# A change to a kernel

A Trainium2 kernel in raw Bass. Each change is traced through the code before it is run; then its result is given, and at the end why.

## The inputs

From the reference program:

~~~python
kernel_name = 'mk_prb_d2_jaxref_r4_862a79'
~~~

The reference program's inputs, by name, type and shape:

~~~text
L0_attn_x: float32 [2, 2048, 256]
L0_attn_Wqa: float32 [256, 64]
L0_attn_Wqb: float32 [64, 256]
L0_attn_Wkva: float32 [256, 32]
L0_attn_Wkvb: float32 [32, 128]
L0_attn_Wout: float32 [256, 256]
L0_attn_bout: float32 [256]
L0_ffn_Wg: float32 [256, 8]
L0_ffn_W_in: float32 [8, 256, 1024]
L0_ffn_W_out: float32 [8, 512, 256]
L1_attn_key_param: float32 [1, 32, 256]
L1_attn_Wq: float32 [256, 256]
L1_attn_bq: float32 [256]
L1_attn_Wk: float32 [256, 256]
L1_attn_bk: float32 [256]
L1_attn_Wv: float32 [256, 256]
L1_attn_bv: float32 [256]
L1_attn_Wo: float32 [256, 256]
L1_attn_bo: float32 [256]
L1_ffn_gate_w: float32 [8, 256]
L1_ffn_lb_bias: float32 [8]
L1_ffn_expert_gate_w: float32 [8, 128, 256]
L1_ffn_expert_up_w: float32 [8, 128, 256]
L1_ffn_expert_down_w: float32 [8, 256, 128]
L1_ffn_shared_gate_w: float32 [256, 256]
L1_ffn_shared_up_w: float32 [256, 256]
L1_ffn_shared_down_w: float32 [256, 256]
~~~

## The kernel

This version passes the check below. Parts that the changes do not touch are left out, as marked.

~~~python
from contextlib import ExitStack
import concourse.bass as bass
from concourse import mybir
F32 = mybir.dt.float32
F32R = mybir.dt.float32r
BF16 = mybir.dt.bfloat16
U32 = mybir.dt.uint32
ALU = mybir.AluOpType
ACT = mybir.ActivationFunctionType
AX = mybir.AxisListType
P = 128
B, S, E = 2, 2048, 256
NT = B * S
TILES = NT // P
EC = E // P
CH = 512
NCH = NT // CH
TPC = CH // P
H, KVH, D = 16, 4, 16
QL, KVL = 64, 32
NX, TOPK, F = 8, 2, 512
# ... lines 22 to 26 left out
LAT = QL + KVL
COMB = LAT + NX
NEG = -1.0e30
PARTS = 3
VW = 32
RUNS = ((0, 3), (3, 2), (5, 1))
STACK = 6 * D
HP = 2
HPAIRS = B * H // HP
TERMS = ((0, 0), (0, 1), (1, 0))
NQ = S // CH
QT = S // P
HEADS = B * H
def stack(d, q, k, n):
    head, cols = n % (H // HP) * HP, bass.ds(n // (H // HP) * S, S)
    for r, (g, m) in enumerate(RUNS):
        rows = slice(g * D, (g + m) * D)
        for h in range(HP):
            yield q[rows, h], d["q_parts"][0:m, bass.ds(head * D + h * D, D), cols].rearrange("a p n -> a p n")
        yield k[rows, :], d["k_parts"][r:r + 1, bass.ds(head // (H // KVH) * D, D), cols].to_broadcast([m, D, S])
def head_values(d, n):
    return d["v"][bass.ds(n // (H // HP) * NQ, NQ), bass.ds(n % (H // HP) // 2, 1)].rearrange("c o p n -> p (c o) n")
class Steps:
    def __init__(self, eng, sem):
        self.eng, self.sem, self.n = eng, sem, 0
    def did(self, ins):
        ins.then_inc(self.sem, 1)
        self.n += 1
    def all_done(self):
        self.eng.wait_ge(self.sem, self.n)
def latents(nc, d, s):
    with ExitStack() as ctx:
        def sb(name, shape, dt=F32):
            return ctx.enter_context(nc.sbuf_tensor(name, shape, dt))
        def pb(name, shape, dt=F32):
            return ctx.enter_context(nc.psum_tensor(name, shape, dt))
        def sem(name):
            return ctx.enter_context(nc.semaphore("lat_" + name))
        ident = s["ident"]
        logits = s["logits"]
        wcomb = sb("wcomb", [P, EC, COMB])
        wqb = sb("wqb", [QL, H * D])
        wqb_swap = sb("wqb_swap", [QL, H * D])
        wkvb = sb("wkvb", [LAT, KVH * D, 2])
        wk = sb("wk", [LAT, KVH * D])
        wk_swap = sb("wk_swap", [LAT, KVH * D])
# ... lines 73 to 79 stand in the diff
        var_eps = sb("var_eps", [P, TPC])
        std = sb("std", [P, TPC])
        rstd = sb("rstd", [P, TPC])
        xn = [sb(f"xn{u}", [P, TPC, E]) for u in range(2)]
        xnT = [sb(f"xnT{u}", [P, EC, CH]) for u in range(2)]
        comb = [sb(f"comb{u}", [COMB, CH]) for u in range(2)]
        by_cos = [sb(f"by_cos{k}", [P, CH]) for k in range(3)]
# ... lines 87 to 93 stand in the diff
        pR = [pb(f"pR{m}", [P, 2, CH]) for m in range(2)]
        pM = pb("pM", [P, 512])
        pV = pM[:, 0:TPC * KVH * D].rearrange("p (t n) -> p t n", t=TPC)
        pL = pT[:, 0, 0:TPC * NX].rearrange("p (t n) -> p t n", t=TPC)
        weights_in = sem("weights_in")
        tables_in = sem("tables_in")
        swapped = sem("swapped")
        x_in = [sem(f"x_in{u}") for u in range(2)]
        stats_ready = sem("stats_ready")
        var_ready = sem("var_ready")
        std_ready = sem("std_ready")
        rstd_ready = sem("rstd_ready")
        xn_ready = sem("xn_ready")
        xn_out = [sem(f"xn_out{u}") for u in range(2)]
        xnT_made = sem("xnT_made")
        xnT_ready = sem("xnT_ready")
        comb_made = sem("comb_made")
        comb_ready = sem("comb_ready")
        vl_made = sem("vl_made")
        vl_ready = sem("vl_ready")
        v_filled = sem("v_filled")
        ident_in = sem("ident_in")
        v_out = [sem(f"v_out{u}") for u in range(2)]
        pair_made = sem("pair_made")
        pair_used = sem("pair_used")
        rot_ready = sem("rot_ready")
        high_ready = sem("high_ready")
        rest_ready = sem("rest_ready")
        mid_ready = sem("mid_ready")
        low_ready = sem("low_ready")
        parts_out = [sem(f"parts_out{k}") for k in range(3)]
        PAIRS = 3
# ... lines 126 to 236 stand in the diff
                (wcomb[:, :, LAT:COMB], d["Wg"].rearrange("(k p) n -> p k n", p=P)),
                (wqb[:], d["Wqb"]),
                (wkvb[QL:LAT], d["Wkvb"].rearrange("k (n two) -> k n two", two=2)),
            ):
                act.dma_start(dst, src).then_inc(weights_in, 16)
            std_of(0)
            act.wait_ge(weights_in, 16 * 5)
            q_pair = wqb[:].rearrange("k (n two) -> k n two", two=2)
            q_swap = wqb_swap[:].rearrange("k (n two) -> k n two", two=2)
            k_pair = wkvb[QL:LAT, :, 0].rearrange("k (n two) -> k n two", two=2)
            k_swap = wk_swap[QL:LAT].rearrange("k (n two) -> k n two", two=2)
            for dst, src in (
                (q_swap[:, :, 0], q_pair[:, :, 1]), (q_swap[:, :, 1], q_pair[:, :, 0]),
                (k_swap[:, :, 0], k_pair[:, :, 1]), (k_swap[:, :, 1], k_pair[:, :, 0]),
                (wk[QL:LAT], wkvb[QL:LAT, :, 0]), (wv[QL:LAT], wkvb[QL:LAT, :, 1]),
# ... lines 252 to 377 stand in the diff
            return ctx.enter_context(nc.sbuf_tensor("at_" + name, shape, dt))
        def pb(name, shape, dt=F32):
            return ctx.enter_context(nc.psum_tensor("at_" + name, shape, dt))
        def sem(name):
            return ctx.enter_context(nc.semaphore("at_" + name))
        attn, ident = s["attn"], s["ident"]
        NA, NB, NE_ = 3, 3, 20
        MR = PARTS
        HALF_T = QT // 2
        QKS = STACK + MR
        q = [s["q0"]] + [sb(f"q{i}", [QKS, HP, S], BF16) for i in range(1, 3)]
        k = [s["k0"]] + [sb(f"k{i}", [QKS, S], BF16) for i in range(1, 3)]
        vs = [sb(f"v{i}", [P, NQ, TPC, VW]) for i in range(3)]
        identb = sb("identb", [P, P], BF16)
        blank = sb("blank", [P, VW])
        hide = sb("hide", [P, CH])
        junk = [sb(f"junk{i}", [P, CH], BF16) for i in range(4)]
        piece_max = sb("piece_max", [P, HP, QT, NQ])
        neg_max = sb("neg_max", [P, HP, QT])
        neg_rest = sb("neg_rest", [P, HP, QT])
        max_parts = sb("max_parts", [P, 2, HP, MR, HALF_T], BF16)
        max_rows = [sb(f"max_rows{i}", [HP * MR * HALF_T, P], BF16) for i in range(2)]
        wt = [sb(f"wt{i}", [P, CH]) for i in range(NE_)]
        raw = [sb(f"raw{i}", [P, CH]) for i in range(2)]
        xrow = [[sb(f"xrow{i}{k}", [P, E]) for k in range(2)] for i in range(2)]
        KT = TOPK * TILES
        regions = [s["down"][:].rearrange("p a b -> p (a b)"), s["to_scores"][:].rearrange("p a b -> p (a b)"),
# ... lines 405 to 413 left out
        logits, gates = s["logits"], s["gates"]
# ... lines 415 to 426 left out
        pA = [pb(f"A{i}", [P, CH]) for i in range(NA)]
        pB = [pb(f"B{i}", [P, CH]) for i in range(NB)]
        pO = [pb(f"O{i}", [P, CH]) for i in range(2)]
# ... lines 430 to 458 left out
        Bp = [(j, kt, max(0, kt - 4 * j) * P) for j in range(NQ) for kt in range(4 * j + 4)]
# ... lines 460 to 462 left out
        END = [sum(1 for b in Bp if b[0] <= j) for j in range(NQ)]
# ... lines 464 to 479 left out
        def wait(eng, sm, v):
            if not isinstance(v, int) or v > 0:
                eng.wait_ge(sm, v)
# ... lines 483 to 486 left out
        def _(sp):
            sp.dma_start(hide[:], d["c_hide"]).then_inc(consts_in, 16)
            def load(n):
                wait(sp, wt_used, PER_B * (n - 2))
                for dst, src in stack(d, q[n % 3], k[n % 3], n):
                    sp.dma_start(dst, src).then_inc(heads_in[n % 3], 16)
                sp.dma_start(vs[n % 3][:].rearrange("p c t n -> p c (t n)"), head_values(d, n)).then_inc(heads_in[n % 3], 16)
            def max_store(n, half, copied):
                sp.wait_ge(a_used, copied)
                for h in range(HP):
                    rows = q[n % 3][STACK:QKS, h, half * S // 2:(half + 1) * S // 2]
                    sp.dma_start(rows.rearrange("a (t n) -> a t n", n=P),
                                 max_rows[half][h * MR * HALF_T:(h + 1) * MR * HALF_T, :]).then_inc(max_in[half], 16)
            sp.dma_start(vs[0][:].rearrange("p c t n -> p c (t n)"), head_values(d, 0)).then_inc(first_values, 16)
            load(1)
# ... lines 502 to 504 left out
            for n in range(HPAIRS):
                last = n == HPAIRS - 1
                max_store(n, 1, PER_A * HPAIRS + 2 if last else PER_A * (n + 1) + M1_SLOT + 2)
                if n + 2 < HPAIRS:
                    load(n + 2)
# ... lines 510 to 512 left out
        def _(pool):
# ... lines 514 to 522 left out
            def fetch(n):
                for w in range(2):
# ... lines 525 to 527 left out
                    pool.dma_start(xrow[n % 2][w][:], d["xn"][t * P:(t + 1) * P]).then_inc(xrow_in[n % 2], 16)
            def dispatch(n):
                pool.wait_ge(xrow_in[n % 2], 32 * (n // 2 + 1))
                for w in range(2):
                    for c in (2 * n + w, TILES + 2 * n + w):
                        pool.indirect_dma_start(
                            out=d["buf"], out_offset=bass.IndirectOffsetOnAxis(ap=s["slot_put"][:, c:c + 1], axis=0),
# ... lines 535 to 570 left out
        def _(act):
            def raw_copy(n, j):
                G = NQ * n + j
                act.wait_ge(wt_used, PER_B * n + HP * END[j])
                wait(act, oT_made, G - 1)
                act.copy(raw[j % 2][:], pO[j % 2][:]).then_inc(o_ready, 1)
            def round_(n, u, first):
                for p in range(NPC):
                    j, kt, q0 = Bp[p]
                    for h in range(HP):
# ... lines 581 to 583 left out
                        act.activation(wt[(HP * p + h) % NE_][:, q0:CH], pB_of(p, h, u)[:, q0:CH], ACT.Exp,
                                       scale=D ** -0.5).then_inc(wt_ready, 1)
                    for jj in range(NQ):
                        late = jj == NQ - 1
# ... lines 588 to 600 left out
            with act.Fori(1, HPAIRS // 2) as j:
                for u in range(2):
                    round_(2 * j + u, u, False)
            raw_copy(HPAIRS - 1, NQ - 1)
        @block.tensor
        def _(pe):
# ... lines 607 to 619 left out
            def piece_b(n, u, p, h):
# ... lines 621 to 627 left out
                pe.matmul(pB_of(p, h, u)[:, q0:CH], k[n % 3][:, kt * P:(kt + 1) * P],
                          q[n % 3][:, h, j * CH + q0:(j + 1) * CH], start=True, stop=True).then_inc(b_made, 1)
            def values(n, p4):
                pe.wait_ge(wt_ready, PER_B * n + HP * (p4 + VG))
                wait(pe, hidden, PER_D * n + DIAG[p4 + VG])
                j = Bp[p4][0]
                if Bp[p4][1] == 0:
                    wait(pe, o_kept, NQ * n + j - 1)
                for p in range(p4, p4 + VG):
                    kt, q0 = Bp[p][1:]
                    for h in range(HP):
                        rows = slice(VW * (2 * h + kt % 2), VW * (2 * h + kt % 2 + 1))
                        late = kt == 1 and q0 > 0
                        if late:
                            pe.matmul(pO[j % 2][rows, 0:q0], blank[:], wt[(HP * p4 + h) % NE_][:, 0:q0],
                                      start=True, stop=False)
                        pe.matmul(pO[j % 2][rows, q0:CH], vs[n % 3][:, kt // TPC, kt % TPC, :],
                                  wt[(HP * p + h) % NE_][:, q0:CH], start=kt < 2 and not late,
                                  stop=kt >= 4 * j + 2).then_inc(wt_used, 1)
            def turn(n, j):
                G = NQ * n + j
                pe.wait_ge(o_ready, G + 1)
                for t in range(TPC):
                    ins = pe.transpose(pX_of(j)[:, t, :], raw[j % 2][:, t * P:(t + 1) * P], ident[:])
                ins.then_inc(oT_made, 1)
# ... lines 653 to 686 left out
            for p in range(NPC):
                for h in range(HP):
                    piece_a(0, p, h)
                if p == M1_AT:
                    pe.wait_ge(a_made, M1_SLOT)
                    pe.sem_inc(a_made, 2)
# ... lines 693 to 703 left out
        def _(dve):
            dve.memset(blank[:], 0.0).then_inc(filled, 1)
            dve.memset(piece_max[:], NEG).then_inc(filled, 1)
            dve.tensor_copy(identb[:], ident[:]).then_inc(filled, 1)
# ... lines 708 to 711 left out
            def choose(p):
                if p < TILES // 2:
                    for t in (2 * p, 2 * p + 1):
                        dve.max(top[:, t], logits[:, t]).then_inc(route_step, 1)
                elif p < TILES:
                    dve.wait_ge(route_step, 2 * (p - TILES // 2) + 2)
                    for t in (2 * p - TILES, 2 * p - TILES + 1):
                        dve.max_index(top_at[:, t], top[:, t], logits[:, t]).then_inc(route_step, 1)
                elif p == 32:
                    dve.tensor_tensor(shifted, logits[:], over_experts(top[:, :, 0]), ALU.subtract).then_inc(route_step, 1)
# ... lines 722 to 736 left out
            def place(p):
# ... lines 738 to 742 left out
                elif COUNT_AT < p <= COUNT_AT + NX:
# ... lines 744 to 746 left out
                    dve.tensor_tensor_scan(by_expert(run_count)[:, :, e], ones, by_expert(tile_count)[:, :, e],
                                           0.0, ALU.mult, ALU.add).then_inc(route_step, 1)
# ... lines 749 to 754 left out
                elif p == 23:
                    dve.wait_ge(route_step, 81)
                    dve.tensor_tensor(run_count, tile_before, chosen, ALU.mult).then_inc(route_step, 1)
# ... lines 758 to 760 left out
                elif p == 25:
                    dve.wait_ge(route_step, 83)
                    dve.tensor_scalar(within, loc, float(CAP), None, ALU.is_lt).then_inc(route_step, 1)
                    dve.tensor_scalar(drop, loc, float(CAP), FAR, ALU.is_ge, ALU.mult).then_inc(route_step, 1)
                    dve.scalar_tensor_tensor(slot, expert.rearrange("p k t -> p (k t)"), float(CAP), loc,
                                             ALU.mult, ALU.add).then_inc(route_step, 1)
# ... lines 767 to 780 left out
                elif p == 31:
                    dve.wait_ge(route_step, 92)
                    for k in range(TOPK):
                        dve.tensor_tensor(prob[:, k], top_shift[:, k], inv, ALU.mult).then_inc(route_step, 1)
                elif p == 32:
                    dve.wait_ge(route_step, 94)
                    dve.tensor_tensor(kept, prob.rearrange("p k t -> p (k t)"), within, ALU.mult).then_inc(route_step, 1)
# ... lines 788 to 796 left out
                elif p == 36:
                    dve.wait_ge(route_step, 98)
                    for k in range(TOPK):
                        dve.tensor_tensor(gates[:, k], kept[:, k * TILES:(k + 1) * TILES], inv_denom,
                                          ALU.mult).then_inc(route_step, 1)
# ... lines 802 to 837 left out
            def keep(n, j):
                dve.wait_ge(oT_made, NQ * n + j + 1)
                dst = attn[:, n // (H // HP) * QT + j * TPC:n // (H // HP) * QT + (j + 1) * TPC,
                           n % (H // HP) * HP:n % (H // HP) * HP + HP, :]
                src = pX_of(j).rearrange("p t (h a n) -> p t h n a", h=HP, n=VW)[:, :, :, 0:D + 1, :]
                dve.tensor_reduce(dst, src, AX.X, ALU.add).then_inc(o_kept, 1)
# ... lines 844 to 868 left out
            for p in range(NPC):
                for h in range(HP):
                    maximum(0, p, h)
                if p == M1_AT:
                    dve.wait_ge(a_used, M1_SLOT)
                    dve.sem_inc(a_used, 2)
# ... lines 875 to 881 left out
def layer1_weights(nc, d, s):
    with ExitStack() as ctx:
        def sb(name, shape, dt=F32):
            return ctx.enter_context(nc.sbuf_tensor("lw_" + name, shape, dt))
        def pb(name, shape, dt=F32):
            return ctx.enter_context(nc.psum_tensor("lw_" + name, shape, dt))
        def sem(name):
            return ctx.enter_context(nc.semaphore("lw_" + name))
        ident = s["ident"]
# ... lines 891 to 898 left out
        wv = sb("wv", [P, EC, E])
# ... lines 900 to 920 left out
        turned = sem("turned")
# ... lines 922 to 939 left out
        def _(sp):
# ... lines 941 to 946 left out
            ):
                sp.dma_start(dst, src, allow_slow_non_contiguous=True).then_inc(small_in, 16)
            for e in range(MLPS):
                i = e % NW
                if e >= NW:
                    sp.wait_ge(turned, 2 * (e - NW + 1))
                if e < NX:
                    gate, up, down = d["expert_gate_w"][e], d["expert_up_w"][e], d["expert_down_w"][e]
                else:
                    part = slice((e - NX) * I1, (e - NX + 1) * I1)
                    gate, up, down = d["shared_gate_w"][part], d["shared_up_w"][part], d["shared_down_w"][:, part]
                sp.dma_start(gate_n[i][:], gate).then_inc(mlp_in[i], 16)
                sp.dma_start(up_n[i][:], up).then_inc(mlp_in[i], 16)
                sp.dma_start(down_n[i][:], halves(down)).then_inc(mlp_in[i], 16)
        @block.tensor
        def _(pe):
            st = Steps(pe, pe_step)
            def mlp(e):
# ... lines 965 to 969 left out
                for k in range(EC):
                    cols = slice(k * P, (k + 1) * P)
                    pe.transpose(pG[b][:, k, :], gate_n[i][:, cols], ident[:])
                    ins = pe.transpose(pG[b][:, EC + k, :], up_n[i][:, cols], ident[:])
                ins.then_inc(turned, 1)
                for k in range(EC):
                    ins = pe.transpose(pD[b][:, k, :], down_n[i][:, k, :], ident[:])
                ins.then_inc(turned, 1)
# ... lines 978 to 1019 left out
        def _(act):
            for e in range(MLPS):
                act.wait_ge(turned, 2 * e + 2)
                act.copy(s["gate_up0"][:, e], pG[e % 2][:]).then_inc(kept, 1)
                act.copy(s["down"][:, e], pD[e % 2][:].rearrange("p k n -> p (k n)")).then_inc(kept, 1)
        @block.gpsimd
        def _(pool):
            pool.memset(s["unsel"][:], 0.0).then_inc(neg_made, 1)
            for g in range(NQ):
                pool.wait_ge(neg_made, g + 1)
                rows = slice(32 * g, 32 * g + NX)
                pool.tensor_scalar(s["neg_rows"][:, g], ident[:, rows].unsqueeze(2).to_broadcast([P, NX, P]), NEG, None,
                                   ALU.mult).then_inc(neg_made, 1)
        @block.vector
        def _(dve):
            st = Steps(dve, dve_step)
            def low(e):
                dve.wait_ge(kept, 2 * e + 1)
                dve.tensor_tensor(s["gate_up1"][:, e], pG[e % 2][:], s["gate_up0"][:, e].bitcast(F32),
                                  ALU.subtract).then_inc(low_kept, 1)
# ... lines 1040 to 1063 left out
            st.did(dve.tensor_tensor(s["values"][:], values4[:].rearrange("p (g n) -> p g n", g=4),
                                     diag_v[:].rearrange("p a n -> p (a n)").unsqueeze(1).to_broadcast([P, 4, 4 * D]),
                                     ALU.mult))
# ... lines 1067 to 1079 left out
def experts(nc, d, s):
    with ExitStack() as ctx:
        def sb(name, shape, dt=F32):
            return ctx.enter_context(nc.sbuf_tensor("ex_" + name, shape, dt))
        def pb(name, shape, dt=F32):
            return ctx.enter_context(nc.psum_tensor("ex_" + name, shape, dt))
        def sem(name):
            return ctx.enter_context(nc.semaphore("ex_" + name))
# ... lines 1088 to 1092 left out
        ident = s["ident"]
# ... lines 1094 to 1125 left out
        def one(ap, m):
            return ap[bass.ds(m, 1)].rearrange("o p t e -> (o p) t e")
        def wait(eng, sm, v):
            if not isinstance(v, int) or v > 0:
                eng.wait_ge(sm, v)
# ... lines 1131 to 1142 left out
        ROUNDS = NX // 2
# ... lines 1144 to 1151 left out
        def _(sp):
            def weights(e):
                wait(sp, w_low, CUTS * e)
                sp.dma_start(raw_in[:], one(win, e)).then_inc(w_loaded, 16)
                sp.dma_start(raw_out[:], one(wout, e)).then_inc(w_loaded, 16)
            def rows(m, i):
                wait(sp, xT_made, m - 1)
                sp.dma_start(x[i][:], one(rows_in, m)).then_inc(x_loaded[i], 16)
# ... lines 1160 to 1173 left out
        def _(pe):
            def turn(m, i):
                pe.wait_ge(x_loaded[i], 16 * (m // 2 + 1))
                wait(pe, xT_low, m)
                for t in range(RT):
                    for k in range(EC):
                        ins = pe.transpose(pXT[:, k, t * P:(t + 1) * P], x[i][:, t, k * P:(k + 1) * P], ident[:])
                ins.then_inc(xT_made, 1)
            def hidden(m, i, w, f):
                wait(pe, h_ready, FC * m + f - 3)
                for a in range(2):
                    terms = [(k, *q) for k in range(EC) for q in TERMS]
                    for n, (k, wq, xq) in enumerate(terms):
                        cols = slice(a * F + f * P, a * F + (f + 1) * P)
# ... lines 1188 to 1228 left out
        def _(act):
# ... lines 1230 to 1232 left out
            def high(m, i, f):
                act.wait_ge(h_ready, FC * m + f + 1)
                act.copy(hT[i][0][:, f, :], h[i][:, f, :]).then_inc(h_high, 1)
# ... lines 1236 to 1246 left out
            def cut(e, w, q):
                raw, parts = pieces(w)[q][0], pieces(w)[q][1:]
# ... lines 1249 to 1278 left out
        def _(dve):
# ... lines 1280 to 1282 left out
            def cut(e, w, q):
                raw, high, low = pieces(w)[q]
# ... lines 1285 to 1305 left out
def mixing(nc, d, s):
    with ExitStack() as ctx:
        def sb(name, shape, dt=F32):
            return ctx.enter_context(nc.sbuf_tensor("mx_" + name, shape, dt))
        def pb(name, shape, dt=F32):
            return ctx.enter_context(nc.psum_tensor("mx_" + name, shape, dt))
        def sem(name):
            return ctx.enter_context(nc.semaphore("mx_" + name))
        ident = s["ident"]
# ... lines 1315 to 1318 left out
        at = [sb(f"at{u}", [P, 2, E]) for u in range(2)]
# ... lines 1320 to 1326 left out
        stats = sb("stats", [P, 2, 6])
        carrier = sb("carrier", [P, 1])
        mean_var = sb("mean_var", [P, 2, 2])
        var_eps = sb("var_eps", [P, 2])
        std = sb("std", [P, 2])
        rstd = sb("rstd", [P, 2])
        over_sum = sb("over_sum", [P, TILES, H])
        xn = [sb(f"xn{u}", [P, 2, E]) for u in range(2)]
        xnT = [sb(f"xnT{u}", [P, EC, 2 * P]) for u in range(2)]
        pA = [pb(f"A{u}", [P, EC, 2 * P]) for u in range(2)]
        pW = [pb(f"W{u}", [P, 2, E]) for u in range(2)]
        pT = [pb(f"T{u}", [P, EC, 2 * P]) for u in range(2)]
        pL = [pb(f"L{u}", [P, 2, NX]) for u in range(2)]
        consts_in = sem("consts_in")
        x_in = [sem(f"x_in{u}") for u in range(2)]
# ... lines 1342 to 1348 left out
        sums = sem("sums")
# ... lines 1350 to 1353 left out
        xnT_made = sem("xnT_made")
        xnT_ready = sem("xnT_ready")
# ... lines 1356 to 1358 left out
        STEPS = TILES // 2
        ROUNDS = STEPS // 2
        x_rows = d["x"].rearrange("b (t w p) e -> (b t) p w e", p=P, w=2)
        xb_rows = d["x1b"].rearrange("(t w p) e -> t p w e", p=P, w=2)
        def wait(eng, sm, v):
            if not isinstance(v, int) or v > 0:
                eng.wait_ge(sm, v)
        def one(ap, t):
            return ap[bass.ds(t, 1)].rearrange("o p w e -> (o p) w e")
        def rounds(eng, tile):
            for t in range(2):
                tile(t, t)
            with eng.Fori(1, ROUNDS) as j:
                for u in range(2):
                    tile(2 * j + u, u)
# ... lines 1374 to 1447 left out
        def _(act):
            def turned(t, u):
                act.wait_ge(aT_made, t + 1)
                wait(act, w_made, t - 1)
                act.copy(aT[u][:], pA[u][:]).then_inc(aT_ready, 1)
            def rest(t, u):
# ... lines 1454 to 1460 left out
                dst = d["x1nT"][:, :, bass.ds(t * 2 * P, 2 * P)].rearrange("k p n -> p k n")
# ... lines 1462 to 1479 left out
        def _(dve):
# ... lines 1481 to 1530 left out
            def logits(t, u):
                dve.wait_ge(logits_made, t + 1)
                dve.tensor_copy(s["logits"][:, bass.ds(2 * t, 2), :], pL[u][:]).then_inc(logits_ready, 1)
# ... lines 1534 to 1552 left out
def weighting(nc, d, s):
    with ExitStack() as ctx:
        def sb(name, shape, dt=F32):
            return ctx.enter_context(nc.sbuf_tensor("wg_" + name, shape, dt))
        def sem(name):
            return ctx.enter_context(nc.semaphore("wg_" + name))
# ... lines 1559 to 1567 left out
        both = sb("both", [P, TILES])
# ... lines 1569 to 1574 left out
        sums = sb("sums", [P, 2, NX])
# ... lines 1576 to 1589 left out
        after = {}
# ... lines 1591 to 1596 left out
        def _(sp):
# ... lines 1598 to 1600 left out
            for b in range(B):
                cols = slice(b * S, (b + 1) * S)
# ... lines 1603 to 1610 left out
            st.did(dve.tensor_tensor(biased[:], s["logits"][:], over_tiles(bias[:]), ALU.add))
# ... lines 1612 to 1657 left out
                dve.tensor_scalar(s["down"][:, e], s["down"][:, e], mean[:, e:e + 1], None, ALU.mult).then_inc(dve_scaled, 1)
        @block.scalar
        def _(act):
# ... lines 1661 to 1664 left out
            for t in range(TILES):
                c = t // TPC
                rows = slice(32 * (c % NQ), 32 * (c % NQ) + NX)
                cols = slice((c // NQ * TPC + t % TPC) * P, (c // NQ * TPC + t % TPC + 1) * P)
# ... lines 1669 to 1684 left out
def layer1(nc, d, s):
    with ExitStack() as ctx:
        def sb(name, shape, dt=F32):
            return ctx.enter_context(nc.sbuf_tensor("l1_" + name, shape, dt))
        def pb(name, shape, dt=F32):
            return ctx.enter_context(nc.psum_tensor("l1_" + name, shape, dt))
        def sem(name):
            return ctx.enter_context(nc.semaphore("l1_" + name))
        ident = s["ident"]
# ... lines 1694 to 1756 left out
        def wait(eng, sm, v):
            if v > 0:
                eng.wait_ge(sm, v)
        block = ctx.enter_context(nc.Block())
        @block.sync
        def _(sp):
            sp.dma_start(z[1][:].rearrange("p t n -> p (t n)"), d["c_seg"]).then_inc(consts_in, 16)
            sp.dma_start(inv_k[:], d["c_inv_k"]).then_inc(consts_in, 16)
            def load(c):
# ... lines 1766 to 1776 left out
        def _(pe):
            def scores(c, t):
# ... lines 1779 to 1782 left out
                for k in range(EC):
                    cols = xT[:, k, c // NQ * S:(c // NQ + 1) * S].rearrange("p (r j) -> p j r", j=QT)
# ... lines 1785 to 1787 left out
            def turn(c, t):
                if t == 0:
                    pe.wait_ge(over_ready, c + 1)
                    pe.wait_ge(z_ready, TPC * min(NCH, c + 2))
                wait(pe, wT_ready, TPC * c + t)
                for g in range(4):
                    ins = pe.transpose(pZ[:, g * P:(g + 1) * P], z[c % 2][:, t, g * P:(g + 1) * P], ident[:])
                ins.then_inc(wT_made, 1)
# ... lines 1796 to 1824 left out
            def down(c, i):
# ... lines 1826 to 1852 left out
        def _(act):
            def turned(c, t):
                act.wait_ge(wT_made, TPC * c + t + 1)
                wait(act, ao_made, TPC * c + t - 1)
                act.activation(wT[t % 2][:].rearrange("p g n -> p (g n)"), pZ[:], ACT.Relu).then_inc(wT_ready, 1)
# ... lines 1858 to 1885 left out
        def _(dve):
# ... lines 1887 to 1891 left out
            def sort(c, step):
# ... lines 1893 to 1898 left out
                low, high = sv[:, :, 0:half], sv[:, :, half:size]
# ... lines 1900 to 1933 left out
            def low(c):
                dve.wait_ge(x_high, c + 1)
                wait(dve, up_made, MLPS * (c - 1))
                dve.tensor_tensor(xp[c % 2][:, 1], xT[:, :, c * CH:(c + 1) * CH], xp[c % 2][:, 0].bitcast(F32),
                                  ALU.subtract).then_inc(x_low, 1)
            def result(c):
                dve.wait_ge(base_in[c % 2], 16 * (c // 2 + 1))
                dve.wait_ge(down_made, MLPS * (c + 1))
                for q in range(PD):
                    rows = sumy[c % 2][:, 2 * q:2 * q + 2, :]
# ... lines 1944 to 1965 left out
def finish(nc, d, s):
    with ExitStack() as ctx:
        def sb(name, shape, dt=F32):
            return ctx.enter_context(nc.sbuf_tensor("fi_" + name, shape, dt))
        def pb(name, shape, dt=F32):
            return ctx.enter_context(nc.psum_tensor("fi_" + name, shape, dt))
        def sem(name):
            return ctx.enter_context(nc.semaphore("fi_" + name))
        ident = s["ident"]
# ... lines 1975 to 1979 left out
        pT = [pb(f"T{u}", [P, EC, 2 * P]) for u in range(2)]
# ... lines 1981 to 1989 left out
        STEPS = TILES // 2
        ROUNDS = STEPS // 2
        part_rows = d["partial"].rearrange("(t w p) e -> t p w e", p=P, w=2)
        out_rows = d["out"].rearrange("b (t w p) e -> (b t) p w e", p=P, w=2)
        def wait(eng, sm, v):
            if not isinstance(v, int) or v > 0:
                eng.wait_ge(sm, v)
        def one(ap, t):
            return ap[bass.ds(t, 1)].rearrange("o p w e -> (o p) w e")
# ... lines 1999 to 2018 left out
            def turn(t, u):
                pe.wait_ge(head_ready, t + 1)
                wait(pe, hT_ready, t - 1)
                for k in range(EC):
                    for w in range(2):
                        ins = pe.transpose(pT[u][:, k, w * P:(w + 1) * P], head[u][:, w, k * P:(k + 1) * P], ident[:])
                ins.then_inc(hT_made, 1)
# ... lines 2026 to 2044 left out
            def copy(t, u):
                act.wait_ge(hT_made, t + 1)
                wait(act, o_made, t - 1)
                act.copy(hT[u][:], pT[u][:]).then_inc(hT_ready, 1)
# ... lines 2049 to 2133 left out
    at = np.arange(P)
# ... lines 2135 to 2166 left out
~~~

## The check

Each version is built for the chip and then run in the instruction-level simulator with its race detector on. The run must end, and the outputs must be finite and agree with the reference within bounds. A version can fail by a data race, a semaphore race, a deadlock, NaN or inf, wrong values, a read of memory that it has not written, or a refusal by the build. The simulator fills memory that was never written with NaN and refuses most reads of bytes that still belong to an earlier tile.

## Change 1, to the kernel above

~~~diff
--- before.py
+++ after.py
@@ -73,7 +73,7 @@
         wv = sb("wv", [LAT, KVH * D])
         cos = sb("cos", [P, S])
         sin = sb("sin", [P, S])
-        x = [sb(f"x{u}", [P, TPC, E]) for u in range(2)]
+        x = [s["down"][:, u * TPC:(u + 1) * TPC] for u in range(2)]
         stats = sb("stats", [P, TPC, 6])
         carrier = sb("carrier", [P, 1])
         mean_var = sb("mean_var", [P, TPC, 2])
@@ -87,7 +87,7 @@
         by_sin = [sb(f"by_sin{k}", [P, CH]) for k in range(3)]
         rot = [sb(f"rot{k}", [P, CH]) for k in range(3)]
         rest = [sb(f"rest{k}", [P, CH]) for k in range(3)]
-        parts = [sb(f"parts{k}", [P, PARTS, CH], BF16) for k in range(3)]
+        parts = [[sb(f"parts{k}{u}", [P, PARTS, CH], BF16) for u in range(2)] for k in range(3)]
         vtok = [sb(f"vtok{u}", [P, KVH, TPC, VW]) for u in range(2)]
         pT = pb("pT", [P, EC, CH])
         pC = pb("pC", [COMB, CH])
@@ -126,111 +126,108 @@
         ROUNDS = NCH // 2
         x_rows = d["x"].rearrange("b (c t p) e -> (b c) p t e", t=TPC, p=P)
         xn_rows = d["xn"].rearrange("(c t p) e -> c p t e", t=TPC, p=P)
-        def one(ap, c):
-            return ap[bass.ds(c, 1)].rearrange("o p t e -> (o p) t e")
-        def rounds(eng, chunk):
-            with eng.Fori(0, ROUNDS - 2) as j:
-                for u in range(2):
-                    chunk(2 * j + u, u, 4)
-            for c in range(NCH - 4, NCH):
-                chunk(c, c % 2, NCH - 1 - c)
+        def wait(eng, sm, v):
+            if v > 0:
+                eng.wait_ge(sm, v)
         def rows_of(k):
             return P if k < 2 else KVH * D
         block = ctx.enter_context(nc.Block())
         @block.sync
         def _(sp):
-            sp.dma_start(x[0][:], x_rows[0]).then_inc(x_in[0], 16)
+            sp.dma_start(x[0], x_rows[0]).then_inc(x_in[0], 16)
             sp.dma_start(ident[:], d["c_ident"]).then_inc(ident_in, 16)
-            sp.dma_start(x[1][:], x_rows[1]).then_inc(x_in[1], 16)
+            sp.dma_start(x[1], x_rows[1]).then_inc(x_in[1], 16)
             sp.dma_start(cos[:], d["c_cos"]).then_inc(tables_in, 16)
             sp.dma_start(sin[:], d["c_sin"]).then_inc(tables_in, 16)
-            for u in range(2):
-                sp.sem_inc(xn_out[u], 16)
-                sp.sem_inc(v_out[u], 16)
-            for k in range(PAIRS):
-                sp.sem_inc(parts_out[k], 16)
-            def xn_store(c, u, load):
+            def xn_store(c):
+                u = c % 2
                 sp.wait_ge(xn_ready, 4 * c + 4)
-                if load:
-                    sp.dma_start(x[u][:], one(x_rows, c + 2)).then_inc(x_in[u], 16)
-                sp.dma_start(one(xn_rows, c), xn[u][:]).then_inc(xn_out[u], 16)
-            def chunk(c, u, behind):
-                if behind >= 2:
-                    xn_store(c + 2, u, behind == 4)
-                sp.wait_ge(vl_ready, 2 * c + 4)
-                sp.dma_start(d["v"][bass.ds(c, 1)].rearrange("o h p n -> p (o h) n"),
+                if c + 2 < NCH:
+                    sp.dma_start(x[u], x_rows[c + 2]).then_inc(x_in[u], 16)
+                sp.dma_start(xn_rows[c], xn[u][:]).then_inc(xn_out[u], 16)
+            def v_store(c):
+                u = c % 2
+                sp.wait_ge(vl_ready, 2 * c + 2)
+                sp.dma_start(d["v"][c].rearrange("h p n -> p h n"),
                              vtok[u][:].rearrange("p h t n -> p h (t n)")).then_inc(v_out[u], 16)
-                for k in range(PAIRS):
-                    sp.wait_ge(low_ready, PAIRS * c + k + 1)
-                    dst = d["q_parts"][:, k * P:(k + 1) * P] if k < 2 else d["k_parts"]
-                    sp.dma_start(dst[:, :, bass.ds(c * CH, CH)].rearrange("a p n -> p a n"),
-                                 parts[k][0:rows_of(k)]).then_inc(parts_out[k], 16)
-                if isinstance(c, int) and c < NCH - 1:
-                    first_heads(c - NQ)
+            def parts_store(c, k):
+                sp.wait_ge(low_ready, PAIRS * c + k + 1)
+                dst = d["q_parts"][:, k * P:(k + 1) * P] if k < 2 else d["k_parts"]
+                sp.dma_start(dst[:, :, c * CH:(c + 1) * CH].rearrange("a p n -> p a n"),
+                             parts[k][c % 2][0:rows_of(k)]).then_inc(parts_out[c % 2], 16)
             def first_heads(r):
-                for k in range(PAIRS):
-                    sp.wait_ge(parts_out[k], 16 * (NQ + 1))
+                for u in range(2):
+                    sp.wait_ge(parts_out[u], 16 * PAIRS * NQ // 2)
                 for i, (dst, src) in enumerate(stack(d, s["q0"], s["k0"], 0)):
                     if i // (HP + 1) == r:
                         sp.dma_start(dst, src).then_inc(s["heads_in"][0], 16)
             for c in range(2):
-                xn_store(c, c, True)
-            rounds(sp, chunk)
+                xn_store(c)
+            for c in range(NCH):
+                parts_store(c, 0)
+                v_store(c)
+                if c + 2 < NCH:
+                    xn_store(c + 2)
+                for k in range(1, PAIRS):
+                    parts_store(c, k)
+                if NQ <= c < NCH - 1:
+                    first_heads(c - NQ)
             for u in range(2):
-                sp.wait_ge(xn_out[u], 16 * (ROUNDS + 1))
-                sp.wait_ge(v_out[u], 16 * (ROUNDS + 1))
-            for k in range(PAIRS):
-                sp.wait_ge(parts_out[k], 16 * (NCH + 1))
+                sp.wait_ge(xn_out[u], 16 * ROUNDS)
+                sp.wait_ge(v_out[u], 16 * ROUNDS)
+                sp.wait_ge(parts_out[u], 16 * PAIRS * ROUNDS)
         @block.gpsimd
         def _(pool):
             def turned(c, k):
-                pool.wait_ge(pair_used, 2 * (PAIRS * c + k) + 6)
+                pool.wait_ge(pair_used, 2 * (PAIRS * c + k) + 2)
+                wait(pool, high_ready, PAIRS * (c - 1) + k + 1)
                 rows = rows_of(k)
                 pool.tensor_tensor(rot[k][0:rows], by_cos[k][0:rows], by_sin[k][0:rows], ALU.add).then_inc(rot_ready, 1)
             def left(c, k):
                 pool.wait_ge(high_ready, PAIRS * c + k + 1)
+                wait(pool, low_ready, PAIRS * (c - 1) + k + 1)
                 rows = rows_of(k)
-                pool.tensor_tensor(rest[k][0:rows], rot[k][0:rows], parts[k][0:rows, 0],
+                pool.tensor_tensor(rest[k][0:rows], rot[k][0:rows], parts[k][c % 2][0:rows, 0],
                                    ALU.subtract).then_inc(rest_ready, 1)
-            def chunk(c, u, behind):
+            for c in range(NCH):
                 turned(c, 0)
-                for k in range(1, PAIRS):
-                    turned(c, k)
-                    left(c, k - 1)
-                left(c, PAIRS - 1)
-            rounds(pool, chunk)
+                left(c, 0)
+                turned(c, 1)
+                turned(c, 2)
+                left(c, 1)
+                left(c, 2)
         @block.scalar
         def _(act):
             def std_of(c):
                 act.wait_ge(var_ready, 5 * c + 5)
                 act.activation(std[:], var_eps[:], ACT.Sqrt).then_inc(std_ready, 1)
-            def xnT_copy(c, u):
+            def xnT_copy(c):
                 act.wait_ge(xnT_made, c + 1)
-                act.copy(xnT[u][:, 0], pT[:, 0]).then_inc(xnT_ready, 1)
-                act.copy(xnT[u][:, 1], pT[:, 1]).then_inc(xnT_ready, 1)
-            def comb_copy(c, u):
+                for k in range(EC):
+                    act.copy(xnT[c % 2][:, k], pT[:, k]).then_inc(xnT_ready, 1)
+            def comb_copy(c):
                 act.wait_ge(comb_made, c + 1)
-                act.copy(comb[u][:], pC[:]).then_inc(comb_ready, 1)
+                act.copy(comb[c % 2][:], pC[:]).then_inc(comb_ready, 1)
             def high(c, k):
                 act.wait_ge(rot_ready, PAIRS * c + k + 1)
-                act.wait_ge(parts_out[k], 16 * (c + 1))
-                act.copy(parts[k][0:rows_of(k), 0], rot[k][0:rows_of(k)]).then_inc(high_ready, 1)
+                wait(act, parts_out[c % 2], 16 * PAIRS * (c // 2))
+                act.copy(parts[k][c % 2][0:rows_of(k), 0], rot[k][0:rows_of(k)]).then_inc(high_ready, 1)
             def mid(c, k):
                 act.wait_ge(rest_ready, PAIRS * c + k + 1)
-                act.copy(parts[k][0:rows_of(k), 1], rest[k][0:rows_of(k)]).then_inc(mid_ready, 1)
-            def chunk(c, u, behind):
+                act.copy(parts[k][c % 2][0:rows_of(k), 1], rest[k][0:rows_of(k)]).then_inc(mid_ready, 1)
+            def chunk(c):
+                if c + 1 < NCH:
+                    xnT_copy(c + 1)
                 high(c, 0)
-                if behind:
-                    xnT_copy(c + 1, 1 - u)
+                mid(c, 0)
                 high(c, 1)
-                mid(c, 0)
-                if behind:
-                    comb_copy(c + 1, 1 - u)
+                if c + 1 < NCH:
+                    comb_copy(c + 1)
                 high(c, 2)
+                if c + 2 < NCH:
+                    std_of(c + 2)
                 mid(c, 1)
-                if behind >= 2:
-                    std_of(c + 2)
-                mid(c, PAIRS - 1)
+                mid(c, 2)
             for dst, src in (
                 (wcomb[:, :, 0:QL], d["Wqa"].rearrange("(k p) n -> p k n", p=P)),
                 (wcomb[:, :, QL:LAT], d["Wkva"].rearrange("(k p) n -> p k n", p=P)),
@@ -252,126 +249,125 @@
             ):
                 act.copy(dst, src).then_inc(swapped, 1)
             std_of(1)
-            xnT_copy(0, 0)
-            comb_copy(0, 0)
-            rounds(act, chunk)
+            xnT_copy(0)
+            comb_copy(0)
+            for c in range(NCH):
+                chunk(c)
         @block.tensor
         def _(pe):
-            def turn(c, u):
+            def turn(c):
                 pe.wait_ge(xn_ready, 4 * c + 4)
-                pe.wait_ge(xnT_ready, 2 * c + 2)
-                if not isinstance(c, int) or c:
-                    pe.wait_ge(vl_ready, 2 * c)
+                wait(pe, xnT_ready, 2 * c)
+                wait(pe, vl_ready, 2 * (c - 1))
                 for t in range(TPC):
                     for k in range(EC):
-                        ins = pe.transpose(pT[:, k, t * P:(t + 1) * P], xn[u][:, t, k * P:(k + 1) * P], ident[:])
+                        ins = pe.transpose(pT[:, k, t * P:(t + 1) * P], xn[c % 2][:, t, k * P:(k + 1) * P], ident[:])
                 ins.then_inc(xnT_made, 1)
-            def combined(c, u):
-                pe.wait_ge(xnT_ready, 2 * c + 4)
-                pe.wait_ge(comb_ready, c + 1)
+            def combined(c):
+                pe.wait_ge(xnT_ready, 2 * c + 2)
+                wait(pe, comb_ready, c)
                 for k in range(EC):
-                    ins = pe.matmul(pC[:], wcomb[:, k, :], xnT[u][:, k, :], start=(k == 0), stop=(k == EC - 1))
+                    ins = pe.matmul(pC[:], wcomb[:, k, :], xnT[c % 2][:, k, :], start=(k == 0), stop=(k == EC - 1))
                 ins.then_inc(comb_made, 1)
-            def pair(c, u, k):
-                n, m = PAIRS * c + k, (PAIRS * u + k) % 2
-                pe.wait_ge(pair_used, 2 * n + 2)
+            def pair(c, k):
+                n = PAIRS * c + k
+                wait(pe, pair_used, 2 * n - 2)
                 for a in range(2):
                     w = (wqb, wqb_swap)[a][:, k * P:(k + 1) * P] if k < 2 else (wk, wk_swap)[a][QL:LAT]
                     rows = slice(0, QL) if k < 2 else slice(QL, LAT)
-                    ins = pe.matmul(pR[m][0:rows_of(k), a], w, comb[u][rows, :], start=True, stop=True)
+                    ins = pe.matmul(pR[n % 2][0:rows_of(k), a], w, comb[c % 2][rows, :], start=True, stop=True)
                 ins.then_inc(pair_made, 1)
-            def v_and_logits(c, u):
-                pe.wait_ge(vl_ready, 2 * c + 2)
+            def v_and_logits(c):
+                wait(pe, vl_ready, 2 * c)
                 for t in range(TPC):
-                    pe.matmul(pV[:, t, :], comb[u][QL:LAT, t * P:(t + 1) * P], wv[QL:LAT, :], start=True, stop=True)
+                    pe.matmul(pV[:, t, :], comb[c % 2][QL:LAT, t * P:(t + 1) * P], wv[QL:LAT, :], start=True, stop=True)
                 for t in range(TPC):
                     cols = slice(t * P, (t + 1) * P)
-                    ins = pe.transpose(pL[:, t, :], comb[u][LAT:COMB, cols], ident[LAT:COMB, LAT:COMB])
+                    ins = pe.transpose(pL[:, t, :], comb[c % 2][LAT:COMB, cols], ident[LAT:COMB, LAT:COMB])
                 ins.then_inc(vl_made, 1)
-            def chunk(c, u, behind):
-                pe.wait_ge(comb_ready, c + 2)
-                pair(c, u, 0)
-                pair(c, u, 1)
-                if behind:
-                    turn(c + 1, 1 - u)
-                pair(c, u, 2)
-                if behind:
-                    combined(c + 1, 1 - u)
-                v_and_logits(c, u)
-            pe.sem_inc(xnT_ready, 2)
-            pe.sem_inc(comb_ready, 1)
-            pe.sem_inc(vl_ready, 2)
-            pe.sem_inc(pair_used, 4)
             pe.wait_ge(ident_in, 16)
-            turn(0, 0)
+            turn(0)
             pe.wait_ge(weights_in, 16 * 5)
-            combined(0, 0)
+            combined(0)
             pe.wait_ge(swapped, 6)
-            rounds(pe, chunk)
+            for c in range(NCH):
+                pe.wait_ge(comb_ready, c + 1)
+                pair(c, 0)
+                if c + 1 < NCH:
+                    turn(c + 1)
+                pair(c, 1)
+                pair(c, 2)
+                if c + 1 < NCH:
+                    combined(c + 1)
+                v_and_logits(c)
         @block.vector
         def _(dve):
-            def statistics(c, u, x_loads):
-                dve.wait_ge(x_in[u], 16 * x_loads)
+            def statistics(c):
+                dve.wait_ge(x_in[c % 2], 16 * (c // 2 + 1))
                 for t in range(TPC):
-                    dve.bn_stats(stats[:, t], x[u][:, t]).then_inc(stats_ready, 1)
+                    dve.bn_stats(stats[:, t], x[c % 2][:, t]).then_inc(stats_ready, 1)
             def variances(c):
                 dve.wait_ge(stats_ready, 4 * c + 4)
+                wait(dve, xn_ready, 4 * c)
                 dve.memset(carrier[:], 0.0)
                 for t in range(TPC):
                     dve.bn_aggr(mean_var[:, t], stats[:, t]).then_inc(var_ready, 1)
                 dve.wait_ge(var_ready, 5 * c + 4)
                 dve.tensor_scalar(var_eps[:], mean_var[:, :, 1], LN_EPS, None, ALU.add).then_inc(var_ready, 1)
-            def normalise(c, u, x_loads):
+            def normalise(c):
                 dve.wait_ge(std_ready, c + 1)
                 dve.reciprocal(rstd[:], std[:]).then_inc(rstd_ready, 1)
                 dve.wait_ge(rstd_ready, c + 1)
-                dve.wait_ge(xn_out[u], 16 * x_loads)
+                wait(dve, xn_out[c % 2], 16 * (c // 2))
+                wait(dve, xnT_made, c - 1)
                 for t in range(TPC):
-                    dve.tensor_scalar(xn[u][:, t], x[u][:, t], mean_var[:, t, 0:1], rstd[:, t:t + 1],
+                    dve.tensor_scalar(xn[c % 2][:, t], x[c % 2][:, t], mean_var[:, t, 0:1], rstd[:, t:t + 1],
                                       ALU.subtract, ALU.mult).then_inc(xn_ready, 1)
-            def products(c, u, k):
-                n, m = PAIRS * c + k, (PAIRS * u + k) % 2
+            def products(c, k):
+                n = PAIRS * c + k
                 rows = rows_of(k)
-                at = bass.ds(c % NQ * CH, CH)
+                at = slice(c % NQ * CH, (c % NQ + 1) * CH)
                 dve.wait_ge(pair_made, n + 1)
-                dve.tensor_tensor(by_cos[k][0:rows], pR[m][0:rows, 0], cos[0:rows, at], ALU.mult).then_inc(pair_used, 1)
-                dve.tensor_tensor(by_sin[k][0:rows], pR[m][0:rows, 1], sin[0:rows, at], ALU.mult).then_inc(pair_used, 1)
+                wait(dve, rot_ready, n - PAIRS + 1)
+                dve.tensor_tensor(by_cos[k][0:rows], pR[n % 2][0:rows, 0], cos[0:rows, at], ALU.mult).then_inc(pair_used, 1)
+                dve.tensor_tensor(by_sin[k][0:rows], pR[n % 2][0:rows, 1], sin[0:rows, at], ALU.mult).then_inc(pair_used, 1)
             def low(c, k):
                 dve.wait_ge(mid_ready, PAIRS * c + k + 1)
-                dve.tensor_tensor(parts[k][0:rows_of(k), 2], rest[k][0:rows_of(k)], parts[k][0:rows_of(k), 1],
+                dve.tensor_tensor(parts[k][c % 2][0:rows_of(k), 2], rest[k][0:rows_of(k)], parts[k][c % 2][0:rows_of(k), 1],
                                   ALU.subtract).then_inc(low_ready, 1)
-            def chunk(c, u, behind):
-                products(c, u, 0)
-                products(c, u, 1)
-                products(c, u, 2)
-                ahead = behind >= 2
+            def values(c):
+                dve.wait_ge(vl_made, c + 1)
+                wait(dve, v_out[c % 2], 16 * (c // 2))
+                dve.tensor_copy(vtok[c % 2][:, :, :, 0:D],
+                                pV.rearrange("p t (h n) -> p h t n", h=KVH)).then_inc(vl_ready, 1)
+                dve.tensor_copy(logits[:, c * TPC:(c + 1) * TPC, :], pL).then_inc(vl_ready, 1)
+            def chunk(c):
+                ahead = c + 2 < NCH
+                products(c, 0)
                 if ahead:
-                    statistics(c + 2, u, c // 2 + 2)
-                low(c, 0)
+                    statistics(c + 2)
+                products(c, 1)
+                products(c, 2)
                 if ahead:
                     variances(c + 2)
+                low(c, 0)
+                values(c)
+                if ahead:
+                    normalise(c + 2)
                 low(c, 1)
-                if ahead:
-                    normalise(c + 2, u, c // 2 + 2)
                 low(c, 2)
-                dve.wait_ge(vl_made, c + 1)
-                dve.wait_ge(v_out[u], 16 * (c // 2) + 16)
-                dve.tensor_copy(vtok[u][:, :, :, 0:D],
-                                pV.rearrange("p t (h n) -> p h t n", h=KVH)).then_inc(vl_ready, 1)
-                dve.tensor_copy(logits[:, bass.ds(c * TPC, TPC), :], pL).then_inc(vl_ready, 1)
             for u in range(2):
                 dve.memset(vtok[u][:], 0.0).then_inc(v_filled, 1)
                 dve.wait_ge(v_filled, 2 * u + 1)
                 dve.memset(vtok[u][:, :, :, D:D + 1], 1.0).then_inc(v_filled, 1)
             dve.wait_ge(v_filled, 4)
             for c in range(2):
-                statistics(c, c, 1)
-                if c:
-                    dve.wait_ge(xn_ready, 4 * c)
+                statistics(c)
                 variances(c)
-                normalise(c, c, 1)
+                normalise(c)
             dve.wait_ge(tables_in, 32)
-            rounds(dve, chunk)
+            for c in range(NCH):
+                chunk(c)
 def attention(nc, d, s):
     with ExitStack() as ctx:
         def sb(name, shape, dt=F32):
~~~

### Trace

1. What the hunks alter, in order.
 - `x` becomes two views of `s["down"]`, slots 0 to 3 and 4 to 7.
 - `parts` gains a second copy per k.
 - `one` and `rounds` go, and a `wait` helper that skips values of 0 or less arrives. Every loop is unrolled over c = 0..7.
 - SP: the pre-increments go. `parts_out` is indexed by parity, and the stores are reordered.
 - Pool: waits on `high_ready` and `low_ready` are added, and the calls are reordered.
 - ACT: reordered, with `parts_out[c % 2]` at 48 per earlier chunk of that parity.
 - PE: the `sem_inc` offsets go. `turn(c + 1)` moves between pairs 0 and 1.
 - DVE: `values` moves ahead of `normalise`, and new waits appear on `xn_ready`, `xnT_made` and `rot_ready`.

2. Does the view of `s["down"]` fit? `act.copy(s["down"][:, e], pD...)` runs over MLPS entries, and `if e < NX ... else` shows more than 8 of them. The source flattens EC blocks of 128 columns, so an entry holds 256 elements. Slots 0 to 7 exist, and `x[u]` is [128, 4, 256]. `x[0]` without `[:]` is already an access pattern, and `x[u][:, t]` gives [128, 256].
 Dtype: `gate_up0` needs `.bitcast(F32)` in `low`, while `down` is scaled in place by `tensor_scalar` with no bitcast. That points to F32, so the SP DMA has no cast. The allocation line is left out.

3. Does another owner need those bytes? `regions` in attention also uses `s["down"]` as scratch, and `layer1_weights` fills it with the real weights. Attention already destroys its contents, so no weights can be resting there before it. Inside latents, only the x loads write there.

4. Space: `x` gave up 2·4·256·4 = 8192 bytes per partition. The new parts add 3·3·512·2 = 9216. Growth is 1024 bytes; the total cannot be formed, as `s` is not shown. PSUM is unchanged at 2+1+4+1 = 8 banks.

5. x and xn reuse. `xn_store(c)` waits `xn_ready` 4c+4 before loading c+2, so `statistics(c)` and `normalise(c)` have finished with x. `statistics(c)` waits 16·(c//2+1): c=0: 16, c=2: 32, c=7: 64. There are four loads per parity, so this agrees.
 `normalise(c)` writes xn after `xn_out` 16·(c//2) and `xnT_made` c-1. For c=2 these are 16 (store 0) and 1 (turn 0); for c=7 they are 48 and 6 (turns 0..5). Both readers are covered, and store c cannot be issued earlier to add a stray 16.

6. Small DVE tiles. `variances(c)` waits `xn_ready` 4c, which covers chunk c-1's readers of `mean_var` and `rstd`. `stats` is rewritten only after `var_ready` 5(c-1)+4. `var_eps` is rewritten after `std_ready` c, and `std` only after `var_ready` 5c+5, itself behind the `xn_ready` wait. The un-signalled `carrier` memset is read by nobody in the printed lines.

7. PE offsets. `pair` waits 2n-2: n=2 waits 2, both products of n=0; n=23 waits 44, products 0..21. That is the previous user of `pR[n % 2]`. `combined(c)` waits `xnT_ready` 2c+2 and `comb_ready` c: 2 and none, then 4 and 1, at last 16 and 7.
 Does a later copy overwrite `comb` or `xnT` too soon? `comb_copy(c+1)` waits `comb_made` c+2; `combined(c+1)` follows `v_and_logits(c-1)` on PE, and the Trainium skill's tensor page says matmuls finish in program order. `xnT_copy(c+1)` waits on `turn(c+1)`, which stands behind `combined(c-1)`. Both old readers are finished.

8. The aliased bank: `pL` lies in `pT[:, 0]`. `turn(c)` waits `xnT_ready` 2c and `vl_ready` 2(c-1); turn 2 needs 4 and 2, so `values(0)` has read pL. `v_and_logits(c)` writes pL after `combined(c+1)`, whose wait 2c+4 means ACT finished both halves of pT. For c=7 there is no further turn, and `combined(7)` already waited 16. pV is protected by `vl_ready` 2c. The Trainium skill's PSUM page makes two engines in one bank and quadrant a collision; these waits separate them.

9. Rotary buffers. `products(c, k)` waits `rot_ready` n-2, equal to 3(c-1)+k+1, so the former `turned` has read `by_cos` and `by_sin`. `turned` waits `high_ready` for the former reader on ACT; `left(c-1, k)`, the other reader of `rot`, is covered by the `pair_used` wait: `products(c, k)` follows `low(c-1, 2)` on DVE, which waited `mid_ready`, and `mid` on ACT had waited `rest_ready`.
 `left` waits `high_ready` for the current rot and high part, and `low_ready` of chunk c-1, which lies behind `mid`, for the old `rest`. All call orders increment in k order: left is 0,1,2, high is 0,1,2 and mid is 0,1,2.

10. Could `parts_out` be met by the wrong increments now that three stores share it? `high(c, 0)` waits 48·(c//2): c=2: 48, c=7: 144. Chunk c's own stores need `low(c, 0)`, behind `mid(c, 0)`, behind that wait on ACT. Everything of c-2 has therefore landed before a new 16 can start, and `high(c, 1)` meets an already settled value.
 `first_heads` waits 96 on each parity. At c=4, parity 0 may be above 96, but chunk 4's stores were issued only after ACT saw 96; parity 1 has only chunks 1 and 3. At c=5 the same argument holds for chunk 5. The columns read belong to chunks 0..3. r = 0, 1, 2 cover all nine stack DMAs. The end waits are 64, 64 and 192, matching 4, 4 and 12 DMAs.

11. Mid and low parts: `mid` overwrites slot 1 after ACT's own `parts_out` wait. `low` writes slot 2 after `mid_ready`, which carries that wait to DVE. `vtok` is guarded by `v_out` 16·(c//2), with its ones column filled beforehand.

12. Deadlock walk, c=0. The prologue gives xn 0 and 1, `xnT_copy(0)` and `comb_copy(0)`. PE issues pair 0, turn 1 and pair 1; DVE does `products(0,0)`, then stats 2, whose load came from the early `xn_store(0)`. Pair 2 needs pair_used 2. ACT's `xnT_copy(1)` needs only turn 1. Pool turned 0, ACT high 0, left 0 and mid 0 follow, letting `low(0,0)` go.
 `combined(1)` and `v_and_logits(0)` feed `values(0)`. `high(0,2)` needs products 2, already ahead of DVE's low. `std_of(2)` needs `variances(2)`, ahead of `low(0,0)`. `normalise(2)` then has its std.

13. Middle trip c=4: turn 5 needs `xn_ready` 24, from `normalise(5)` in DVE trip 3, and `vl_ready` 8 from `values(3)`. `normalise(6)` needs `xn_out[0]` 48, with store 4 issued in SP trip 2. SP's order part 0, v, xn, parts 1 and 2 matches DVE's low 0, values, normalise, low 1 and 2. At c=6 and 7 every `c + 2` action disappears on SP, ACT and DVE together, and `c + 1` at 7 on PE and ACT. No cycle appears.

14. Weighing: the riskiest new access is x inside `s["down"]`, closed by attention's own use of that region as scratch and the `xn_ready` wait. Next is the shared `parts_out`, closed by `wait(act, parts_out[c % 2], ...)`. The remaining doubt is the unseen SBUF total and the dtype of `down`. The forecast is that it passes.

Verdict before the run: it passes the check (chance of passing: 86 in 100).

### Result

The version passed the check. It also gave the right result on a Trainium2 chip.

## Why change 1 passed

A near version failed with a data race:

~~~text
PsumBankConflict: PSUM bank conflict (core 0): PE WRITE(pM) and the earlier PE WRITE(pM) both use PSUM bank 7, partitions 0-31, and nothing orders them: the earlier instruction is PE instruction #30 and engine PE is only synchronized with PE instructions through #20. PSUM collision: two Tensor Engine matmuls from different row tiles (stationary operands at SBUF partitions 64 and 96, tiling mode 32x128) write the same PSUM bank quadrant (partitions 0-127 and 0-127) without ordering. The PE array runs different row tiles of one tiling mode concurrently; on trn2 this is NRT error 1004 (PSUM_COLLISION) at 4 or more fp32 columns per matmul and silently wrong sums at 1-2 columns.
[cut]
~~~

From that version to this one:

~~~diff
--- before.py
+++ after.py
@@ -95,5 +95,5 @@
         pM = pb("pM", [P, 512])
         pV = pM[:, 0:TPC * KVH * D].rearrange("p (t n) -> p t n", t=TPC)
-        pL = pM[:, TPC * KVH * D:TPC * (KVH * D + NX)].rearrange("p (t n) -> p t n", t=TPC)
+        pL = pT[:, 0, 0:TPC * NX].rearrange("p (t n) -> p t n", t=TPC)
         weights_in = sem("weights_in")
         tables_in = sem("tables_in")
@@ -122,5 +122,5 @@
         mid_ready = sem("mid_ready")
         low_ready = sem("low_ready")
-        parts_out = [sem(f"parts_out{u}") for u in range(2)]
+        parts_out = [sem(f"parts_out{k}") for k in range(3)]
         PAIRS = 3
         ROUNDS = NCH // 2
@@ -259,4 +259,5 @@
                 pe.wait_ge(xn_ready, 4 * c + 4)
                 wait(pe, xnT_ready, 2 * c)
+                wait(pe, vl_ready, 2 * (c - 1))
                 for t in range(TPC):
                     for k in range(EC):
~~~

The easiest place to break is where the logits transposes land. In `v_and_logits`, the value matmuls take their stationary operand from `comb[c % 2][QL:LAT, ...]`, which starts at partition 64. The transposes take `comb[c % 2][LAT:COMB, cols]`, which starts at 96. These are different row tiles, issued back to back with no wait between them. The PSUM page says that different row tiles may not write one bank at the same time.

The near version placed `pL` in `pM` beside `pV`, and the message reports two PE writes to `pM`, bank 7, from partitions 64 and 96, unordered. Here `pL = pT[:, 0, 0:TPC * NX]` puts the transposes in another bank.

That alias adds a reader to pT, `dve.tensor_copy(logits[...], pL)`, so the next overwrite must follow it. `wait(pe, vl_ready, 2 * (c - 1))` in `turn` does this: turn 2 waits for 2, both copies of chunk 0. In the other direction, `combined(c + 1)` waits `xnT_ready` 2c+4, so ACT has copied pT out before `pL` is written.

The `parts_out` hunk also differs, but three names cover both uses: `parts_out[c % 2]` needs only two of them.

The trace in hindsight. The forecast was right. Step 8 decided it for the pT alias: it orders PE's writes against ACT's and DVE's reads. Its gap is the pair the near run failed on: it never compares the row tiles at partitions 64 and 96, which the separate banks of `pV` and `pL` keep apart. Step 7 likewise used program order without raising row tiles.

Step 6 holds: `std_of(c)` waits `var_ready` 5c+5, `variances(c)` raises that count only after its `xn_ready` wait of 4c, and the reciprocal of chunk c-1 lies before that point.

Steps 2, 3 and 4 rested on left-out lines: dtype and allocation of `s["down"]`, its scratch use, and the space total. The result settles all three.

To carry over. When matmuls or transposes of one tiling mode whose stationary operands start at different partitions write PSUM without a wait or an explicit drain between them, check that they use different banks or different quadrants of a bank. If one output is moved into another tile's bank, check that the next writer of that bank waits for the new reader.
